# A change to a kernel

A Trainium2 kernel in Tile. Each change is traced through the code before it is run; then its result is given, and at the end why.

## The inputs

The reference program's inputs, by name, type and shape:

~~~text
x: float32 [16, 192, 64, 64]
L0_conv_ln1_w: float32 [192]
L0_conv_ln1_b: float32 [192]
L0_conv_in_proj_w: float32 [384, 192]
L0_conv_in_proj_b: float32 [384]
L0_conv_dw_k: float32 [192, 1, 3, 3]
L0_conv_le_k: float32 [192, 1, 3, 3]
L0_conv_decay_logits: float32 [4, 192]
L0_conv_mix_logits: float32 [4, 192]
L0_conv_input_scale: float32 [4, 192]
L0_conv_bn_w: float32 [192]
L0_conv_bn_b: float32 [192]
L0_conv_out_proj_w: float32 [192, 192]
L0_conv_out_proj_b: float32 [192]
L0_conv_ln2_w: float32 [192]
L0_conv_ln2_b: float32 [192]
L0_conv_fc1_w: float32 [768, 192]
L0_conv_fc1_b: float32 [768]
L0_conv_fc2_w: float32 [192, 768]
L0_conv_fc2_b: float32 [192]
L1_conv_w1: float32 [48, 192]
L1_conv_gamma: float32 [48]
L1_conv_beta: float32 [48]
L1_conv_running_mean: float32 [48]
L1_conv_running_var: float32 [48]
L1_conv_w2: float32 [1728, 48]
L1_conv_b2: float32 [1728]
L1_conv_bias: float32 [192]
~~~

## The kernel

This version passes the check below. Parts that the changes do not touch are left out, as marked.

~~~python
from contextlib import ExitStack
import concourse.bass as bass
import concourse.tile as tile
from concourse import mybir
from concourse.masks import make_identity
from concourse._compat import with_exitstack
F32 = mybir.dt.float32
AF = mybir.ActivationFunctionType
ALU = mybir.AluOpType
AX = mybir.AxisListType
PSUM = bass.MemoryType.PSUM
C = 192
HW = 64
NPIX = HW * HW
RW = HW + 2
CH = 512
HCH = CH // 2
CR = CH // HW
NCH = NPIX // CH
GR = 2 * CR
NG = HW // GR
NFC = 6
RED = 48
NTAP = 4
GC = 8
NCG = C // GC
BR = 16
NB = HW // BR
AR = CR // 2
PARTS = ((1, 2), (2, 9), (9, 16), (16, 21), (21, NCG))
(LN1W, LN1B, INB, GTB, DW, LE, DEC, MIX, ISC, BNW, BNB, OUTB, LN2W, LN2B, FC2B, BIAS, B2) = (
    0, 1, 2, 3, 4, 13, 22, 26, 30, 34, 35, 36, 37, 38, 39, 40, 41)
NPRM = 50
@with_exitstack
def conv_block_kernel(ctx: ExitStack, tc: tile.TileContext, x, prm, w_in, w_out, w_fc1, b_fc1, w_fc2, w1, bn1, w2, out):
# ... lines 36 to 38 left out
    n_half = n_img_all // 2
    xv = x.rearrange("b c h w -> b c (h w)")
    ov = out.rearrange("b c h w -> b c (h w)")
    HALF = (slice(0, 64), slice(64, 128))
    def stt(o, in0, scalar, in1, **kw):
        nc.vector.scalar_tensor_tensor(o, in0, scalar, in1, ALU.mult, ALU.add, **kw)
    def load_cls3(dst, src):
        v = src.rearrange("(t p) n -> p t n", p=64)
        nc.sync.dma_start(dst[0:64], v)
        nc.sync.dma_start(dst[64:128], v)
    cp = ctx.enter_context(tc.tile_pool(name="const", bufs=1))
    dram = ctx.enter_context(tc.tile_pool(name="dram", bufs=1, space=bass.MemoryType.DRAM))
    GE = 2 * GC * BR
    pg_d = [dram.tile([n_half, NB, 2 * HW, (hi - lo) * GE], F32, tag=f"pg_d{i}", name=f"pg_d{i}")
            for i, (lo, hi) in enumerate(PARTS)]
    mixed_d = dram.tile([n_half, NB, 2 * HW, NCG, GC * BR], F32, tag="mixed_d", name="mixed_d")
    dv_d = dram.tile([NCG, 3, 128, GC], F32, tag="dv_d", name="dv_d")
    lv_d = dram.tile([NCG, 2, 5, 128, GC // 2], F32, tag="lv_d", name="lv_d")
    pt3 = cp.tile([128, 3, NPRM], F32, tag="pt3", name="pt3")
    eps5 = cp.tile([128, 1], F32, tag="eps5", name="eps5")
    eps6 = cp.tile([128, 1], F32, tag="eps6", name="eps6")
    ident = cp.tile([128, 128], F32, tag="ident", name="ident")
    k2 = ctx.enter_context(tc.tile_pool(name="k2", bufs=1))
    wo = k2.tile([128, C], F32, tag="wo", name="wo")
    wo2 = k2.tile([128, C], F32, tag="wo2", name="wo2")
    wf1 = k2.tile([128, 3, NFC * 128], F32, tag="wf1", name="wf1")
    place = k2.tile([128, 5 * HW * (GC // 2)], F32, tag="place", name="place")
    wf2 = place[:, 0:NFC * C].rearrange("p (m c) -> p m c", m=NFC)
    bf1 = k2.tile([128, NFC], F32, tag="bf1", name="bf1")
    w1t = k2.tile([128, 3, RED], F32, tag="w1t", name="w1t")
    w2t = k2.tile([RED, NTAP, C], F32, tag="w2t", name="w2t")
    b1 = k2.tile([RED, 4], F32, tag="b1", name="b1")
    s1 = k2.tile([RED, 1], F32, tag="s1", name="s1")
    pv = k2.tile([128, 2, NPRM], F32, tag="pv", name="pv")
    mean64 = k2.tile([128, 64], F32, tag="mean64", name="mean64")
    def load_weights(k):
        if k == 0:
            nc.gpsimd.memset(mean64, 1.0 / C)
            nc.sync.dma_start(wo, w_out[0:128])
            for q in HALF:
                nc.sync.dma_start(wo2[q], w_out[128:C])
        elif k == 1:
            load_cls3(wf1, w_fc1)
        elif k == 2:
            nc.sync.dma_start(wf2, w_fc2.rearrange("(m p) c -> p m c", p=128))
        elif k == 3:
            nc.sync.dma_start(bf1, b_fc1)
            load_cls3(w1t, w1)
            nc.sync.dma_start(w2t, w2[:, 0:NTAP, :])
        else:
            nc.sync.dma_start(b1, bn1)
            nc.sync.dma_start(pv[:, 0], prm[0:128])
            for q in HALF:
                nc.sync.dma_start(pv[q, 1], prm[128:C])
    def squeeze_scale():
        nc.scalar.activation(s1, b1[:, 3:4], AF.Sqrt, bias=eps5[0:RED])
        nc.vector.reciprocal(s1, s1)
        nc.vector.tensor_mul(s1, s1, b1[:, 0:1])
    def hidden_bias(pb):
        for m in range(NFC):
            for t in range(3):
                nc.tensor.matmul(pb[:, m:m + 1], wf1[0:64, t, 128 * m:128 * m + 128],
                                 pt3[0:64, t, LN2B:LN2B + 1], start=(t == 0), stop=(t == 2))
        nc.vector.tensor_add(bf1, bf1, pb[:, 0:NFC])
    def scale_hidden(t):
        nc.scalar.activation(wf1[:, t], wf1[:, t], AF.Copy, scale=pt3[:, t, LN2W:LN2W + 1])
    n_blk = n_half * NB
    NPG = n_blk * GE
    lowp = ctx.enter_context(tc.tile_pool(name="low", bufs=1))
    low = lowp.tile([128, NPG + 5 * HW * (GC // 2)], F32, tag="low", name="low")
    pg_even = low[:, 0:NPG].rearrange("p (n k c j) -> p n k c j", k=2, c=GC, j=BR)
    lm_even = low[:, NPG:].rearrange("p (k m c) -> p k m c", k=5, m=HW)
    tiles3 = lambda a: a.rearrange("p (t n) -> p t n", t=3)
    y_low = low[:, 0:6 * CH].rearrange("p (t w e) -> p t w e", t=3, w=2)
    x2s = [tiles3(low[:, (6 + 3 * i) * CH:(9 + 3 * i) * CH]) for i in range(2)]
    mxs = [tiles3(low[:, (12 + 3 * i) * CH:(15 + 3 * i) * CH]) for i in range(2)]
    early = ExitStack()
    ce = early.enter_context(tc.tile_pool(name="early", bufs=1))
    ones = ce.tile([128, 128], F32, tag="ones", name="ones")
    bias_g = ce.tile([128, C], F32, tag="bias_g", name="bias_g")
    dec_b = ce.tile([128, 2, C // 2], F32, tag="dec_b", name="dec_b")
    bias_q = ce.tile([128, 3, C // 2], F32, tag="bias_q", name="bias_q")
    stats = ce.tile([128, C, 6], F32, tag="stats", name="stats")
    mask = ce.tile([128, 2, 1, HW], F32, tag="mask", name="mask")
    mats = [{"dm": ce.tile([128, 3, HW, GC], F32, tag=f"dm{i}", name=f"dm{i}")} for i in range(2)]
    mats[0]["lm"] = lm_even
    SB_ = 2 * 2 * C * BR
    mid = ce.tile([128, SB_], F32, tag="mid", name="mid")
    mats[1]["lm"] = mid[:, NPG:NPG + 5 * HW * (GC // 2)].rearrange("p (k m c) -> p k m c", k=5, m=HW)
    dev = mid[:, NPG + 5 * HW * (GC // 2):NPG + 5 * HW * (GC // 2) + 2 * C].rearrange("p (e c) -> p e c", e=2)
    lm_first = place.rearrange("p (k m c) -> p k m c", k=5, m=HW)
    lm_of = lambda g: lm_first if g == 1 else mats[g % 2]["lm"]
    bn_sc = cp.tile([128, 2], F32, tag="bn_sc", name="bn_sc")
    bn_bi = cp.tile([128, 2], F32, tag="bn_bi", name="bn_bi")
    mv = cp.tile([128, 2, 2], F32, tag="mv", name="mv")
    def load_dm(g):
        for i, q in enumerate(HALF):
            v = dv_d[g, :, 0:1, :]
            src = bass.AP(v.tensor, v.offset, [[GC, HW], [128 * GC, 3], [1, HW * GC]])
            (nc.sync, nc.gpsimd)[i].dma_start(mats[g % 2]["dm"][q].rearrange("p k m c -> p k (m c)"), src)
    def load_lm(g):
        n = GC // 2
        for i, q in enumerate(HALF):
            v = lv_d[g, i, :, 0:1, :]
            src = bass.AP(v.tensor, v.offset, [[n, HW], [128 * n, 5], [1, HW * n]])
            (nc.sync, nc.gpsimd)[i].dma_start(lm_of(g)[q].rearrange("p k m c -> p k (m c)"), src)
    def load_x2(n):
        p, c = divmod(n, NCH)
        lo, hi = c * CH, (c + 1) * CH
        for i, q in enumerate(HALF):
            nc.sync.dma_start(x2s[n % 2][q], xv[2 * p + i, :, lo:hi].rearrange("(t p) n -> p t n", p=64))
    LASTC = 32 - GC
    def load_y(n, y, queues, ts=(0, 1, 2), last=32):
        p, c = divmod(n, NCH)
        for t, q, i, c0 in ((0, slice(0, 128), 0, 0), (1, slice(0, 128), 1, 0), (2, HALF[0], 0, 128), (2, HALF[1], 1, 128)):
            if t in ts:
                nq = (q.stop - q.start) // 32
                ih, i8 = divmod(2 * p + i, n_half)
                v = mixed_d[i8, c // 2, HALF[ih]].rearrange("w g e -> w (g e)")[:, c0 * BR:(c0 + 32 * nq) * BR]
                for wh in range(2):
                    vw = v[32 * wh:32 * wh + 32].rearrange("w (q e) -> q w e", q=nq)
                    qd, k = (q, wh) if t < 2 else (HALF[wh], i)
                    if last < 32:
                        for b, ncb in ((0, 32), (1, last)):
                            p0 = qd.start + 32 * b
                            queues[0].dma_start(y[p0:p0 + 32, t, k, 0:ncb * BR], vw[b, :, 0:ncb * BR])
                    elif len(queues) == 1:
                        queues[0].dma_start(y[qd, t, k], vw)
                    else:
                        for b in range(nq):
                            p0 = qd.start + 32 * b
                            queues[b % 2].dma_start(y[p0:p0 + 32, t, k], vw[b])
    def turn_back(y, mx, half, t):
        kinds = ("p k (c j) -> p j k c", "p (r k w) -> p r k w") if t < 2 else ("p k (c j) -> p k j c", "p (k r w) -> p k r w")
        blocks = y[:, t].rearrange(kinds[0], j=BR)
        r = slice(half * CR, (half + 1) * CR)
        nc.vector.transpose(mx[:, t].rearrange(kinds[1], k=2, w=32), blocks[:, r] if t < 2 else blocks[:, :, r])
    ctx.enter_context(tc.manual_schedule(engines={
        mybir.EngineType.PE, mybir.EngineType.DVE, mybir.EngineType.Activation, mybir.EngineType.SP, mybir.EngineType.Pool}))
    with ExitStack() as stage:
        ka = stage.enter_context(tc.tile_pool(name="ka", bufs=1))
        wi = ka.tile([128, 3, NCG, 2, GC], F32, tag="wi", name="wi")
        lo = slice(0, 64)
        w0 = place[:, 0:NFC * C].rearrange("p (t n) -> p t n", t=3)
        room = wf1.rearrange("p t m -> p (t m)")
        cut = lambda p, at_, n: room[0:p, at_:at_ + n]
        dg = cut(64, 768, 576).rearrange("p (t k n) -> p t k n", t=3, k=3)
        lnb = cut(64, 1344, 384).rearrange("p (t n) -> p t n", t=3)
# ... lines 187 to 189 left out
        dec = ka.tile([64, 3, 4], F32, tag="dec", name="dec")
        gain = ka.tile([64, 3, 4], F32, tag="gain", name="gain")
        tmp = ka.tile([64, 3, 4], F32, tag="tmp", name="tmp")
        red = ka.tile([64, 3], F32, tag="red", name="red")
        bp = ka.tile([64, 3], F32, tag="bp", name="bp")
        sv = ka.tile([64, 3, 3, 3], F32, tag="sv", name="sv")
        ind = ka.tile([128, 3], F32, tag="ind", name="ind")
        gts = {}
        def bank():
            return psa.tile([128, CH], F32, tag="pb", name="pb")
# ... lines 200 to 212 left out
        def decays():
            nc.scalar.activation(dec, pt3[lo, :, DEC:DEC + 4], AF.Sigmoid)
            nc.vector.tensor_scalar(dec, dec, 0.05, 0.995, ALU.max, ALU.min)
            nc.scalar.activation(tmp, pt3[lo, :, ISC:ISC + 4], AF.Tanh)
            nc.vector.tensor_scalar_add(tmp, tmp, 1.0)
            nc.vector.tensor_reduce(red, pt3[lo, :, MIX:MIX + 4], AX.X, ALU.max)
            for t in range(3):
                nc.vector.tensor_scalar(gain[:, t], pt3[lo, t, MIX:MIX + 4], red[:, t:t + 1], None, ALU.subtract)
            nc.scalar.activation(gain, gain, AF.Exp)
        def gains():
            nc.vector.tensor_reduce(red, gain, AX.X, ALU.add)
            nc.vector.reciprocal(red, red)
            nc.vector.tensor_mul(gain, gain, tmp)
            nc.vector.tensor_scalar(tmp, dec, -1.0, 1.0, ALU.mult, ALU.add)
            nc.vector.tensor_mul(gain, gain, tmp)
            for t in range(3):
                nc.vector.tensor_scalar_mul(gain[:, t], gain[:, t], red[:, t:t + 1])
        def diagonals(t):
            for k, v in enumerate((pt3[lo, t, GTB:GTB + 1], dec[:, t, 2:3], dec[:, t, 3:4])):
                nc.vector.tensor_scalar_mul(dg[:, t, k], ident[lo, lo], v)
            nc.vector.tensor_scalar_mul(lnb[:, t], ones[lo], pt3[lo, t, LN1B:LN1B + 1])
        def gate_bias():
            pb = bank()
            for t in range(3):
                nc.tensor.matmul(pb[:, 0:C], lnb[:, t], w0[lo, t, C:2 * C], start=(t == 0), stop=False)
            for t in range(3):
                nc.tensor.matmul(pb[:, 64 * t:64 * t + 64], ones[lo], dg[:, t, 0], start=False, stop=(t == 2))
            nc.vector.tensor_copy(bias_g, pb[:, 0:C])
        def by_half(dst, src):
            for i, q in enumerate(HALF):
                nc.vector.tensor_copy(dst[q].rearrange("p (g c) -> p g c", c=GC // 2),
                                      src[q].rearrange("p (g i c) -> p g i c", i=2, c=GC // 2)[:, :, i])
        def decay_rows():
            pd = bank()[:, 0:2 * C].rearrange("p (k c) -> p k c", k=2)
            for t in range(3):
                for k in range(2):
                    nc.tensor.matmul(pd[:, k, 64 * t:64 * t + 64], ones[lo], dg[:, t, 1 + k],
                                     start=(t == 0 and k == 0), stop=(t == 2 and k == 1))
            for k in range(2):
                by_half(dec_b[:, k], pd[:, k])
        def projection_bias():
            pbp = bank()
            for t in range(3):
                for u in range(3):
                    nc.tensor.matmul(pbp[lo, t:t + 1], w0[lo, u, 64 * t:64 * t + 64], pt3[lo, u, LN1B:LN1B + 1],
                                     start=(u == 0), stop=(u == 2))
            nc.vector.tensor_add(bp, pbp[lo, 0:3], pt3[lo, :, INB])
            nc.vector.memset(ind, 1.0)
            nc.vector.tensor_add(ind[:, 1:2], ident[:, 63:64], ident[:, 127:128])
            nc.vector.tensor_add(ind[:, 2:3], ident[:, 0:1], ident[:, 64:65])
        def tap_sums(t):
            taps9 = pt3[lo, t, DW:DW + 9].rearrange("p (i j) -> p j i", j=3)
            for k, rr in enumerate((slice(0, 3), slice(1, 3), slice(0, 2))):
                nc.vector.tensor_reduce(sv[:, t, k, 1:3], taps9[:, 0::2, rr], AX.X, ALU.add)
                nc.vector.tensor_reduce(sv[:, t, k, 0:1], taps9[:, 1:2, rr], AX.X, ALU.add)
                nc.vector.tensor_add(sv[:, t, k, 0:1], sv[:, t, k, 0:1], sv[:, t, k, 1:2])
                nc.vector.tensor_add(sv[:, t, k, 0:1], sv[:, t, k, 0:1], sv[:, t, k, 2:3])
            nc.vector.tensor_scalar_mul(sv[:, t], sv[:, t], bp[:, t:t + 1])
            nc.vector.tensor_scalar_mul(sv[:, t, :, 1:3], sv[:, t, :, 1:3], -1.0)
        def columns():
            pi = bank()
            nc.tensor.transpose(pi[0:3, 0:128], ind, ident)
            nc.vector.tensor_copy(indt, pi[0:3, 0:128])
        def sums_across(k):
            pr = bank()
            for t in range(3):
                nc.tensor.transpose(pr[0:3, 64 * t:64 * t + 64], sv[:, t, k], ident[lo, lo])
            nc.vector.tensor_copy(svt, pr[0:3, 0:C])
        def conv_bias(k):
            pq = bank()
            nc.tensor.matmul(pq[:, 0:C], indt, svt, start=True, stop=True)
            by_half(bias_q[:, k], pq[:, 0:C])
        slot = lambda k: cut(64, 384 * (k % 2), 384).rearrange("p (t n) -> p t n", t=3)
        def vector(k):
            gv = slot(k)
            nc.vector.memset(gv, 0.0)
            if k < 3:
                nc.vector.tensor_copy(gv[:, :, 62:65], pt3[lo, :, DW + 3 * k:DW + 3 * k + 3])
            elif k < 6:
                le = pt3[lo, :, LE + 3 * (k - 3):LE + 3 * (k - 3) + 3]
                nc.vector.tensor_copy(gv[:, :, 62:65], le[:, :, ::-1])
            else:
                nc.vector.tensor_copy(gv[:, :, 63:64], gain[:, :, k - 4:k - 3])
        def runs(t):
            gv = slot(4)
            if t == 0:
                nc.vector.memset(imp, 0.0)
            for k, vec in ((0, gv[:, t, 63:127]), (1, gv[:, t, 63::-1])):
                run = cut(64, 1856 + 64 * k, 64)
                nc.vector.tensor_scalar_mul(dcol, ones[lo, 0:64], dec[:, t, k:k + 1])
                nc.vector.tensor_copy(imp[:, 0:1], gain[:, t, k:k + 1])
                nc.vector.tensor_tensor_scan(run, dcol, imp, 0.0, ALU.mult, ALU.add)
                nc.vector.tensor_add(vec, vec, run)
        def positions(k):
            pg = bank()
            for t in range(3):
                nc.tensor.transpose(pg[:, 64 * t:64 * t + 64], slot(k)[:, t], ident[lo, lo])
            gts[k] = ka.tile([128, C], F32, tag="gt", name="gt", bufs=4)
            nc.scalar.copy(gts[k], pg[:, 0:C])
        def store_vector(k, part):
            queue = (nc.sync, nc.gpsimd)[part % 2]
            if k < 3:
                n = NCG // 2
                queue.dma_start(dv_d[part * n:part * n + n, k].rearrange("g s c -> s g c"),
                                  gts[k].rearrange("s (g c) -> s g c", c=GC)[:, part * n:part * n + n])
            else:
                n = NCG // 4
                queue.dma_start(lv_d[part * n:part * n + n, :, k - 3].rearrange("g i s c -> s (g i) c"),
                                  gts[k].rearrange("s (g c) -> s g c", c=GC // 2)[:, 2 * part * n:2 * part * n + 2 * n])
        side = {}
        def beside(n, f, *args):
            side.setdefault(n, []).append((f, args))
# ... lines 325 to 352 left out
        xp = stage.enter_context(tc.tile_pool(name="xa", bufs=4))
        sp = stage.enter_context(tc.tile_pool(name="sa", bufs=2))
        stg = stage.enter_context(tc.tile_pool(name="stg", bufs=1))
        psa = stage.enter_context(tc.tile_pool(name="psa", bufs=1, space=PSUM))
        n_ac = n_pairs * NCH
        per = BR // AR
# ... lines 359 to 361 left out
        def load_a(n):
            blk, part = divmod(n, per)
            p, u = divmod(blk, 2)
            xa = xp.tile([128, 3, CH], F32, tag="xa", name="xa")
            for i, q in enumerate(HALF):
                for t in range(3):
                    (nc.sync, nc.gpsimd)[i].dma_start(
                        xa[q, t].rearrange("p (g n) -> p g n", n=128), xr[2 * p + i, u, :, t, part * AR:(part + 1) * AR])
            ast[n]["xa"] = xa
        def pixels(n, t, g):
            return ast[n]["xa"][:, t, g * 128:(g + 1) * 128]
        def turn(n):
            xt = psa.tile([128, 3, AR, 128], F32, tag="xt", name="ps_xt")
            for t in range(3):
                for g in range(AR):
                    nc.tensor.transpose(xt[:, t, g], pixels(n, t, g), ident)
            ast[n].update(xt=xt, st6=sp.tile([128, AR, 2, 6], F32, tag="st6", name="st6"),
                          mv=sp.tile([128, AR, 2, 2], F32, tag="mva", name="mva"))
        def variance(n, g):
            s = ast[n]
            for i, q in enumerate(HALF):
                nc.vector.bn_stats(s["st6"][:, g, i], s["xt"][:, :, g, q])
                nc.vector.bn_aggr(s["mv"][:, g, i], s["st6"][:, g, i])
        def deviation(n):
            rs = sp.tile([128, AR, 2], F32, tag="rsa", name="rsa")
            nc.scalar.activation(rs, ast[n]["mv"][:, :, :, 1], AF.Sqrt, bias=eps6)
            nc.vector.reciprocal(rs, rs)
            ast[n]["rs"] = rs
        def project(n):
            blk, part = divmod(n, per)
            if part == 0:
                if blk % 2:
                    both_i = mid.rearrange("p (i o j) -> p i o j", i=2, j=BR)
                else:
                    both_i = stg.tile([128, 2, 2 * C, BR], F32, tag="stg", name="stg")
                stag[blk] = [both_i[:, i] for i in range(2)]
            for g in range(AR):
                ps = [psa.tile([128, 2 * C], F32, tag=f"pj{i}", name=f"ps_pj{i}", bufs=2) for i in range(2)]
# ... lines 400 to 408 left out
        def each(blk):
            p, u = divmod(blk, 2)
            for i in range(2):
                ih, i8 = divmod(2 * p + i, n_half)
                for par, q in enumerate(HALF):
                    yield i, par, q, i8, 2 * u + par, HALF[ih]
        def store_first(blk):
            for i, par, q, i8, b, qh in each(blk):
                (nc.gpsimd, nc.sync)[par].dma_start(pg_even[qh, i8 * NB + b].rearrange("p k c j -> p (k c j)"),
                                                    stag[blk][i][q, 0:2 * GC].rearrange("p o j -> p (o j)"))
        def store(blk, d, queues):
            lo_, hi_ = PARTS[d]
            for i, par, q, i8, b, qh in each(blk):
                queues[par].dma_start(pg_d[d][i8, b, qh],
                                      stag[blk][i][q, lo_ * 2 * GC:hi_ * 2 * GC].rearrange("p o j -> p (o j)"))
        for dst, src in ((pt3, prm), (w0, w_in)):
# ... lines 425 to 466 left out
    with ExitStack() as stage:
        kb = stage.enter_context(tc.tile_pool(name="kb", bufs=1))
        pg_odd = [kb.tile([128, n_blk, 2, GC, BR], F32, tag="pg_o0", name="pg_o0"),
                  mid[:, 0:NPG].rearrange("p (n k c j) -> p n k c j", k=2, c=GC, j=BR)]
        wb = stage.enter_context(tc.tile_pool(name="wb", bufs=2))
        psb = stage.enter_context(tc.tile_pool(name="psb", bufs=2, space=PSUM))
# ... lines 473 to 475 left out
        bst = [dict() for _ in range(n_bp)]
        def load_pg(g, queue=nc.sync, i0=0, i1=n_half):
            s = grp[g]
            s["pg"] = pg_even if g % 3 == 0 else pg_odd[g % 3 - 1]
            if g:
                d = [lo_ <= g < hi_ for lo_, hi_ in PARTS].index(True)
                lo_ = (g - PARTS[d][0]) * GE
                queue.dma_start(s["pg"].rearrange("p n k c j -> p n (k c j)")[:, i0 * NB:i1 * NB],
                                pg_d[d][i0:i1, :, :, lo_:lo_ + GE].rearrange("i b p e -> p (i b) e"))
        def depthwise(k):
            g, c = divmod(k, hp_)
            s = grp[g]
            ps = psb.tile([128, 2, CH], F32, tag="d", name="ps_d", bufs=2)
            def part(di, src, dst, stop=False):
                for ih, q in enumerate(HALF):
                    for i, o in enumerate(HALF):
                        ch = c + hp_ * i
                        nc.tensor.matmul(dst(ps[o, ih]), mats[g % 2]["dm"][q, di + 1, :, ch], src(s["pg"][q, :, 0, ch]),
                                         start=(di == 0), stop=stop)
# ... lines 495 to 501 left out
            q = wb.tile([128, 2, CH], F32, tag="q", name="q", bufs=3)
# ... lines 503 to 507 left out
        def tables(k):
            bst[k]["tab"] = []
            for d in range(2):
                tab = wb.tile([128, 2 * CH], F32, tag=f"tab{d}", name=f"tab{d}")
                nc.scalar.activation(tab.rearrange("p (n h) -> p n h", h=HW), mask[:, d].broadcast_to([128, n_img_all, HW]),
                                     AF.Copy, scale=dec_b[:, d, k:k + 1])
                bst[k]["tab"].append(tab)
        def scans(k):
            q = bst[k]["q"].rearrange("p i n -> p (i n)")
            bst[k]["v"] = []
            for d in range(2):
                tab = bst[k]["tab"][d]
                v = wb.tile([128, 2, CH], F32, tag=f"v{d}", name=f"v{d}")
                vf = v.rearrange("p i n -> p (i n)")
                if d == 0:
                    nc.vector.tensor_tensor_scan(vf, tab, q, 0.0, ALU.mult, ALU.add)
                else:
                    nc.vector.tensor_tensor_scan(vf[:, ::-1], tab[:, ::-1], q[:, ::-1], 0.0, ALU.mult, ALU.add)
                bst[k]["v"].append(v)
        def lmul(k, m, src, dst, start, stop):
            g, c = divmod(k, hp_)
            for i, q in enumerate(HALF):
                for ih, o in enumerate(HALF):
                    nc.tensor.matmul(dst(bst[k]["ps"][i][o]), lm_of(g)[q, m, :, c], src(q, ih), start=start, stop=stop)
        def local(k):
            bst[k]["ps"] = [psb.tile([128, CH], F32, tag="l", name="ps_l", bufs=4) for _ in range(2)]
            img = lambda a: a.rearrange("p (n h) -> p n h", h=HW)
            q = bst[k]["q"]
            lmul(k, 1, lambda h, ih: q[h, ih], lambda a: a, True, False)
            lmul(k, 0, lambda h, ih: img(q[h, ih])[:, :, 0:HW - 1], lambda a: img(a)[:, :, 1:HW], False, False)
            lmul(k, 2, lambda h, ih: img(q[h, ih])[:, :, 1:HW], lambda a: img(a)[:, :, 0:HW - 1], False, False)
        def vertical(k):
            for d in range(2):
                lmul(k, 3 + d, lambda h, ih: bst[k]["v"][d][h, ih], lambda a: a, False, d == 1)
        def sigmoid(k):
            g, c = divmod(k, hp_)
            bst[k]["sg"] = []
            for i in range(2):
                ch = c + hp_ * i
                n = g * GC + ch
                sg = wb.tile([128, CH], F32, tag="sg", name="sg", bufs=2)
                nc.scalar.activation(sg.rearrange("p (i j b) -> p i j b", b=NB, j=BR),
                                     grp[g]["pg"][:, :, 1, ch].rearrange("p (i b) j -> p i j b", b=NB),
                                     AF.Sigmoid, bias=bias_g[:, n:n + 1])
                bst[k]["sg"].append(sg)
        def gate(k):
            g, c = divmod(k, hp_)
            s = grp[g]
            blocks = lambda a: a.rearrange("p (n j) -> p n j", j=BR)
            for i in range(2):
                ch = c + hp_ * i
                o = s["pg"][:, :, 0, ch]
                nc.vector.tensor_mul(o, blocks(bst[k]["ps"][i]), blocks(bst[k]["sg"][i]))
                nc.vector.bn_stats(stats[:, g * GC + ch], o)
            bst[k].clear()
            if c == hp_ - 1:
                if g == NCG - 1:
                    for i in range(2):
                        for wh in range(2):
                            w0_ = 32 * wh
                            (nc.sync, nc.gpsimd)[wh].dma_start(y_low[2 * w0_ + 32:2 * w0_ + 64, 2, i, LASTC * BR:],
                                                              s["pg"][w0_:w0_ + 32, i * NB, 0].rearrange("p c j -> p (c j)"))
                nc.gpsimd.dma_start(mixed_d[:, :, :, g].rearrange("i b p e -> p (i b) e"),
                                    s["pg"][:, :, 0].rearrange("p n c j -> p n (c j)"))
                s.clear()
        def moments(cls):
            chs = (slice(0, 128), slice(128, C))[cls]
            v = stats.rearrange("p c (e k) -> p k e c", k=3)
            return v[:, 1, :, chs], v[:, 2, :, chs], dev[:, :, chs]
        def spread(cls):
            means, sums2, dv = moments(cls)
            n = (128, C - 128)[cls]
            pm = psb.tile([128, CH], F32, tag="l", name="pm", bufs=4)
            for e in range(2):
                nc.tensor.matmul(pm[:, 0:n], ones, means[:, e], start=(e == 0), stop=(e == 1))
            nc.vector.scalar_tensor_tensor(dv, pm[:, 0:n].unsqueeze(1).broadcast_to([128, 2, n]), -1.0 / 256.0, means,
                                           ALU.mult, ALU.add)
            nc.vector.tensor_mul(dv, dv, dv)
            nc.vector.scalar_tensor_tensor(dv, sums2, 2.0 / (n_half * HW), dv, ALU.mult, ALU.add)
        def batch_norm(cls):
            means, _, dv = moments(cls)
            pq = psb.tile([128, CH], F32, tag="l", name="pq", bufs=4)
            for part in (slice(0, 128),) if cls == 0 else HALF:
                for j, src in enumerate((means, dv)):
                    for e in range(2):
                        nc.tensor.matmul(pq[part, j:j + 1], src[:, e], ones[:, 0:1], start=(e == 0), stop=(e == 1))
            nc.vector.tensor_scalar_mul(mv[:, cls], pq[:, 0:2], 1.0 / 256.0)
            sc, bi = bn_sc[:, cls:cls + 1], bn_bi[:, cls:cls + 1]
            nc.scalar.activation(sc, mv[:, cls, 1:2], AF.Sqrt, bias=eps5)
            nc.vector.reciprocal(sc, sc)
            nc.vector.tensor_mul(sc, sc, pv[:, cls, BNW:BNW + 1])
            nc.vector.tensor_mul(bi, sc, mv[:, cls, 0:1])
            nc.vector.tensor_sub(bi, pv[:, cls, BNB:BNB + 1], bi)
        load_pg(0)
        load_pg(1, nc.sync, 0, n_half - 2)
        load_pg(1, nc.gpsimd, n_half - 2, n_half)
        for d in range(1, len(PARTS)):
            store(blk, d, (nc.sync, nc.sync))
        load_pg(2)
        for k in range(-2, n_bp + 1):
            if 0 <= k + 1 < n_bp:
                tables(k + 1)
            if k >= 1:
                vertical(k - 1)
                gate(k - 1)
                g, c = divmod(k, hp_)
                if c == 0 and 0 < g < NCG - 1:
                    load_lm(g + 1)
                if c == 0 and g == 3:
                    load_weights(2)
                if c == 0 and g + 2 < NCG:
                    load_pg(g + 2)
                if c == hp_ - 2 and g + 2 < NCG:
                    load_dm(g + 2)
            if 0 <= k + 1 < n_bp:
                scans(k + 1)
            if k == -2:
                hidden_bias(psb.tile([128, CH], F32, tag="l", name="pb_h", bufs=4))
# ... lines 626 to 636 left out
            if k == n_bp - hp_:
                load_y(0, y_low, (nc.sync,), (0, 1))
                load_x2(0)
                load_x2(1)
            if k == n_bp - hp_ // 2:
                load_y(0, y_low, (nc.sync,), (2,), LASTC)
        turn_back(y_low, mxs[0], 0, 0)
        spread(1)
        turn_back(y_low, mxs[0], 0, 1)
        batch_norm(1)
        turn_back(y_low, mxs[0], 0, 2)
    early.close()
    k3 = ctx.enter_context(tc.tile_pool(name="k3", bufs=1))
    n_img = 2
    ximg = [k3.tile([128, 3, HW + 1, RW], F32, tag=f"ximg{i}", name=f"ximg{i}") for i in range(n_img)]
    def border(xi):
        nc.gpsimd.memset(xi[:, :, 0:1], 0.0)
        nc.gpsimd.memset(xi[:, :, :, 0:1], 0.0)
        nc.gpsimd.memset(xi[:, :, :, RW - 1:RW], 0.0)
    spare = ximg[1].rearrange("p t h w -> p (t h w)")
    ys = {n // 2: spare[:, (n - 2) * 3 * CH:n * 3 * CH].rearrange("p (t w e) -> p t w e", t=3, w=2) for n in range(2, NCH, 2)}
    ys[0] = y_low
    warm = k3.tile([128, 1], F32, tag="warm", name="warm")
    pool2 = k3.tile([128, 3, 2], F32, tag="pool2", name="pool2")
    hp2 = ctx.enter_context(tc.tile_pool(name="h2", bufs=2))
    wp = ctx.enter_context(tc.tile_pool(name="w2", bufs=1))
    op = ctx.enter_context(tc.tile_pool(name="o2", bufs=2))
    ps2 = ctx.enter_context(tc.tile_pool(name="ps2", bufs=1, space=PSUM))
    n_ch = n_pairs * NCH
    NPS = NFC // 2
    st = [dict() for _ in range(n_ch)]
    pst = [dict() for _ in range(n_pairs)]
    def both(ps, w, rhs, start, stop):
        for i, q in enumerate(HALF):
            nc.tensor.matmul(ps[q], w(i), rhs(i), start=start, stop=stop)
    def img_of(n):
        r = 1 + (n % NCH) * CR
        return ximg[(n // NCH) % n_img][:, :, r:r + CR, 1:1 + HW]
    def rows(a):
        return a.rearrange("p (h w) -> p h w", w=HW)
    def load(n):
        if n >= 2:
            load_x2(n)
        st[n].update(x2=x2s[n % 2])
    def load_mixed(n):
        if n % 2 == 0 and n >= NCH:
            ys[n // 2] = y_low
            load_y(n, y_low, (nc.sync,))
    def unmix(n):
        for t in range(3 if n else 0):
            turn_back(ys[n // 2], mxs[n % 2], n % 2, t)
        st[n].update(mx=mxs[n % 2])
    def bn_gelu(n):
        mx = st[n]["mx"]
        nc.scalar.activation(mx[:, 0:2], mx[:, 0:2], AF.Gelu, bias=bn_bi[:, 0:1], scale=bn_sc[:, 0:1])
        nc.scalar.activation(mx[:, 2], mx[:, 2], AF.Gelu, bias=bn_bi[:, 1:2], scale=bn_sc[:, 1:2])
    def products(n, t):
        if not -2 <= n < n_ch - 1:
            return
        ps = ps2.tile([128, 2, CH], F32, tag="f1", name="ps_o", bufs=2)
        pm, po = ps[:, :, HCH:CH], ps[:, :, 0:HCH]
        if t < 2:
            at(mean, n + 1, pm, ("sm", "sq")[t])
        at(out_proj, n + 2, t, po)
        if t == 0:
            at(center, n + 1, pm)
        if t == 1 and 0 <= n + 1 < n_ch:
            st[n + 1]["pw"] = pm
        at(residual, n + 2, t, po)
    cols = lambda a: a.rearrange("p r (k w) -> p r k w", k=2)
    def out_proj(n, t, ps):
        s = st[n]
        for wh, qr in enumerate(HALF):
            for i, q in enumerate(HALF):
                nc.tensor.matmul(ps[q, wh], wo2[qr, 64 * t:64 * t + 64], s["mx"][qr, 2, 256 * i:256 * i + 256],
                                 start=True, stop=False)
        for wh in range(2):
            for i, q in enumerate(HALF):
                nc.tensor.matmul(ps[q, wh].rearrange("p (r w) -> p r w", w=32), wo[:, 64 * t:64 * t + 64],
                                 cols(rows(s["mx"][:, i]))[:, :, wh], start=False, stop=True)
    def residual(n, t, ps):
        s, img = st[n], img_of(n)
        for wh in range(2):
            nc.vector.scalar_tensor_tensor(cols(img[:, t])[:, :, wh], ps[:, wh].rearrange("p (r w) -> p r w", w=32),
                                           pt3[:, t, OUTB:OUTB + 1], cols(rows(s["x2"][:, t]))[:, :, wh], ALU.add, ALU.add)
        if t == 1:
            s["sum"] = hp2.tile([128, 3, HCH], F32, tag="sm", name="sm", bufs=1)
            nc.vector.tensor_add(rows(s["sum"][:, 0:2].rearrange("p k n -> p (k n)")), img[:, 0], img[:, 1])
        if t == 2:
            sm = s["sum"]
            s["sm"] = [sm[:, j] for j in range(3)]
            sums(*(rows(sm[:, j]) for j in (0, 1, 2, 0, 1)), img[:, 2, 0:CR // 2], img[:, 2, CR // 2:CR])
    def sums(o0, o1, ox, a0, a1, b0, b1):
        lo, hi = HALF
        for o, a, b in ((o0[lo], a0[lo], b0[lo]), (ox[lo], a0[hi], b0[hi]), (ox[hi], a1[lo], b1[lo]), (o1[hi], a1[hi], b1[hi])):
            nc.vector.tensor_add(o, a, b)
    def mean(n, ps, what):
        s0, s1, sx = st[n][what]
        for k, kinds in enumerate(((s0, sx), (sx, s1))):
            for i, a in enumerate(kinds):
                nc.tensor.matmul(ps[HALF[i], k], mean64[HALF[k]], a[HALF[k]], start=True, stop=True)
    def center(n, pm):
        s, img = st[n], img_of(n)
        h = hp2.tile([128, 3, CH], F32, tag="h2", name="h2")
        hr = CR // 2
        for k in range(2):
            nc.vector.tensor_sub(h.rearrange("p t (h w) -> p t h w", w=HW)[:, :, k * hr:(k + 1) * hr], img[:, :, k * hr:(k + 1) * hr],
                                 rows(pm[:, k]).unsqueeze(1).broadcast_to([128, 3, hr, HW]))
        s.update(h=h)
    def squares(n):
        s = st[n]
        sq = wp.tile([128, 3, CH], F32, tag="sq2", name="sq2")
        nc.scalar.activation(sq, s["h"], AF.Square)
        nc.vector.tensor_add(sq[:, 0], sq[:, 0], sq[:, 1])
        v = sq.rearrange("p t (k n) -> p t k n", k=2)
        sums(v[:, 0, 0], v[:, 0, 1], v[:, 1, 0], v[:, 0, 0], v[:, 0, 1], v[:, 2, 0], v[:, 2, 1])
        s.update(sq=(v[:, 0, 0], v[:, 0, 1], v[:, 1, 0]))
    def normalize(n):
        s = st[n]
        rs = hp2.tile([128, CH], F32, tag="rs2", name="rs2", bufs=1)
        nc.scalar.activation(rs.rearrange("p (k n) -> p k n", k=2), s["pw"], AF.Sqrt, bias=eps6)
        nc.scalar.activation(warm, eps6, AF.Gelu)
        nc.vector.reciprocal(rs, rs)
        nc.vector.tensor_mul(s["h"], s["h"], rs.unsqueeze(1).broadcast_to([128, 3, CH]))
    def first(n, k):
        s = st[n]
        s["gl", k] = []
        for m in (2 * k, 2 * k + 1):
            pf = ps2.tile([128, 2, CH], F32, tag="f1", name="ps_f1", bufs=2)
            for t in range(3):
                for i, q in enumerate(HALF):
                    for j, o in enumerate(HALF):
                        m0 = 128 * m + 64 * j
                        nc.tensor.matmul(pf[o, i], wf1[q, t, m0:m0 + 64], s["h"][q, t], start=(t == 0), stop=(t == 2))
            gl = wp.tile([128, 2, CH], F32, tag="gl", name="gl", bufs=4)
            nc.scalar.activation(gl, pf, AF.Gelu, bias=bf1[:, m:m + 1])
            s["gl", k].append(gl)
    def second(n, k):
        s = st[n]
        if k == 0:
            s["po"] = [ps2.tile([128, CH], F32, tag="f2", name="ps_f2", bufs=3) for _ in range(3)]
        for j, gl in enumerate(s.pop(("gl", k))):
            m = 2 * k + j
            for t in range(3):
                both(s["po"][t], lambda i: wf2[:, m, 64 * t:64 * t + 64], lambda i: gl[:, i], m == 0, m == NFC - 1)
    def final(n):
        p, c = divmod(n, NCH)
        if c == 0:
            pst[p]["sums"] = hp2.tile([128, 3, NCH], F32, tag="sums", name="sums")
        img = img_of(n)
        for t in range(3):
            nc.vector.scalar_tensor_tensor(img[:, t], rows(st[n]["po"][t]), pt3[:, t, FC2B:FC2B + 1], img[:, t],
                                           ALU.add, ALU.add, accum_out=pst[p]["sums"][:, t, c:c + 1])
        st[n].clear()
    def pooled(p):
        s = pst[p]
        pool = hp2.tile([128, 3], F32, tag="pool", name="pool")
        nc.vector.tensor_reduce(pool, s["sums"], AX.X, ALU.add)
        for i, q in enumerate(HALF):
            nc.vector.tensor_scalar_mul(pool2[q, :, i], pool[q], 1.0 / NPIX)
    def squeeze(p):
        s = pst[p]
        pt = ps2.tile([128, CH], F32, tag="a", name="ps_t")
        for t in range(3):
            nc.tensor.matmul(pt[0:RED, 0:2], w1t[:, t], pool2[:, t], start=(t == 0), stop=(t == 2))
        red = hp2.tile([RED, 2], F32, tag="red2", name="red2")
        nc.vector.tensor_scalar(red, pt[0:RED, 0:2], b1[:, 2:3], s1, ALU.subtract, ALU.mult)
        nc.vector.tensor_scalar(red, red, b1[:, 1:2], 0.0, ALU.add, ALU.max)
        s["red"] = red
    def excite(p):
        s = pst[p]
        pk = ps2.tile([128, 3, NTAP, 1], F32, tag="a", name="ps_k")
        for t in range(3):
            for k in range(NTAP):
                both(pk[:, t, k], lambda i: w2t[:, k, 64 * t:64 * t + 64], lambda i: s["red"][:, i:i + 1], True, True)
        taps = hp2.tile([128, 3, NTAP], F32, tag="taps", name="taps")
        nc.vector.tensor_add(taps, pk[:, :, :, 0], pt3[:, :, B2:B2 + NTAP])
        s["taps"] = taps
    def dynamic(p, g, t):
        xi, taps, r = ximg[p % n_img], pst[p]["taps"], g * GR
        o = op.tile([128, GR, HW], F32, tag="o", name="o")
        for k in range(NTAP):
            src = xi[:, t, r + k // 3:r + k // 3 + GR, k % 3:k % 3 + HW]
            w = taps[:, t, k:k + 1]
            if k == 0:
                nc.scalar.activation(o, src, AF.Identity, bias=pt3[:, t, BIAS:BIAS + 1], scale=w)
            else:
                stt(o, src, w, o)
        for i, q in enumerate(HALF):
            nc.gpsimd.dma_start(ov[2 * p + i, 64 * t:64 * t + 64, r * HW:(r + GR) * HW], o[q].rearrange("p h w -> p (h w)"))
    def dynamic_last(p, g, t, dg, queues=(nc.gpsimd, nc.sync)):
        xi, taps, r = ximg[p % n_img], pst[p]["taps"], g * GR
        o = wp.tile([128, GR, HW], F32, tag="gl", name="ol", bufs=4)
        src = lambda k, r0, nr: xi[:, t, r0 + k // 3:r0 + k // 3 + nr, k % 3:k % 3 + HW]
        if dg is None:
            for k in range(NTAP):
                w = taps[:, t, k:k + 1]
                if k == 0:
                    nc.scalar.activation(o, src(k, r, GR), AF.Identity, bias=pt3[:, t, BIAS:BIAS + 1], scale=w)
                else:
                    stt(o, src(k, r, GR), w, o)
        else:
            ps = ps2.tile([128, 2, CH], F32, tag="f1", name="ps_d", bufs=2)
            for k in range(NTAP):
                for i, q in enumerate(HALF):
                    for h in range(2):
                        nc.tensor.matmul(rows(ps[HALF[h], i]), dg[q, k, q], src(k, r + h * CR, CR)[q],
                                         start=(k == 0), stop=(k == NTAP - 1))
            nc.scalar.activation(o.rearrange("p h w -> p (h w)"), ps.rearrange("p k n -> p (k n)"), AF.Identity,
                                 bias=pt3[:, t, BIAS:BIAS + 1])
        for i in range(2):
            if dg is None:
                nc.sync.dma_start(ov[2 * p + i, 64 * t:64 * t + 64, r * HW:(r + GR) * HW], o[HALF[i]].rearrange("p h w -> p (h w)"))
            for h in range(2 if dg is not None else 0):
                r0 = r + h * CR
                queues[h].dma_start(ov[2 * p + i, 64 * t:64 * t + 64, r0 * HW:(r0 + CR) * HW],
                                                  o[HALF[h], i * CR:(i + 1) * CR].rearrange("p h w -> p (h w)"))
    def at(f, n, *a):
        if n is not None and 0 <= n < n_ch:
            f(n, *a)
    pieces = []
    def piece():
        if pieces:
            dynamic(*pieces.pop(0))
    for n in range(-3, n_ch + 1):
        ended = (n - 1) // NCH if n >= NCH and (n - 1) % NCH == NCH - 1 else None
        if n + 5 < NCH and (n + 5) % 2 == 0:
            load_y(n + 5, ys[(n + 5) // 2], (nc.sync, nc.gpsimd) if n == -3 else (nc.gpsimd,))
        if n == -3:
            border(ximg[0])
        if n == 0:
            nc.vector.memset(pool2, 0.0)
        if n == NCH - 3:
            border(ximg[1])
        early_, late_ = (n + 3, None) if n != -1 else (None, 2)
        at(load, n + 3)
        at(unmix, early_)
        at(load_mixed, n + 4)
        at(first, n, 0)
        at(bn_gelu, early_)
        products(n, 0)
        piece()
        at(squares, n + 1)
        at(second, n - 1, NPS - 1)
        at(final, n - 1)
        if ended is not None:
            pooled(ended)
        at(first, n, 1)
        products(n, 1)
        if ended is not None:
            squeeze(ended)
        at(second, n, 0)
        piece()
        at(normalize, n + 1)
        at(first, n, 2)
        if ended is not None:
            excite(ended)
            if ended < n_pairs - 1:
                pieces += [(ended, g, t) for g in range(NG) for t in range(3)]
        products(n, 2)
        at(second, n, 1)
        at(unmix, late_)
        at(bn_gelu, late_)
    last = n_pairs - 1
    def taps_on_diagonals(j):
        dg = mxs[j].rearrange("p t n -> p (t n)")[:, 0:NTAP * 128].rearrange("p (k m) -> p k m", k=NTAP)
        for k in range(NTAP):
            nc.vector.tensor_scalar_mul(dg[:, k], ident, pst[last]["taps"][:, 2 - j, k:k + 1])
        return dg
    dg2 = taps_on_diagonals(0)
    dynamic_last(last, 0, 0, None)
    dg1 = taps_on_diagonals(1)
    dynamic_last(last, 1, 0, None)
    dynamic_last(last, 0, 2, dg2)
    dynamic_last(last, 1, 2, dg2)
    dynamic_last(last, 2, 0, None)
    dynamic_last(last, 2, 2, dg2)
    dynamic_last(last, 3, 0, None)
    dynamic_last(last, 3, 2, dg2)
    dynamic_last(last, 0, 1, None)
    for g in range(1, NG):
        dynamic_last(last, g, 1, dg1, (nc.scalar, nc.sync))
def _layout(i):
    import numpy as np
    f = {k: np.asarray(v) for k, v in i.items()}
    p0, p1 = "L0_conv_", "L1_conv_"
    col = lambda v: v.reshape(C, -1)
    prm = [f[p0 + "ln1_w"], f[p0 + "ln1_b"], f[p0 + "in_proj_b"][:C], f[p0 + "in_proj_b"][C:], f[p0 + "dw_k"],
           f[p0 + "le_k"], f[p0 + "decay_logits"].T, f[p0 + "mix_logits"].T, f[p0 + "input_scale"].T, f[p0 + "bn_w"],
# ... lines 926 to 938 left out
    }
    return {k: np.ascontiguousarray(v) for k, v in laid.items()}
def kernel(**inputs):
    import concourse.bacc as _bacc
    from concourse.bass_utils import run_bass_kernel_spmd as _run
    nc = _bacc.Bacc("TRN2", target_bir_lowering=False, num_devices=1)
    arrays, args = {}, []
    for name, a in _layout(inputs).items():
        arrays[f"in_{name}_dram"] = a
        args.append(nc.dram_tensor(f"in_{name}_dram", a.shape, mybir.dt.from_np(a.dtype), kind="ExternalInput").ap())
    args.append(nc.dram_tensor("out_0_dram", inputs["x"].shape, F32, kind="ExternalOutput").ap())
    with tile.TileContext(nc) as tc:
        conv_block_kernel(tc, *args)
    r = _run(nc, [arrays], core_ids=[0])
    return r.results[0]["out_0_dram"]
~~~

## The check

Each version is built for the chip and then run in the instruction-level simulator with its race detector on. The run must end, and the outputs must be finite and agree with the reference within bounds. A version can fail by a data race, a semaphore race, a deadlock, NaN or inf, wrong values, a read of memory that it has not written, or a refusal by the build. The simulator fills memory that was never written with NaN and refuses most reads of bytes that still belong to an earlier tile. Tile gives a tile its slot at its first write; tiles of one tag take their slots in the order in which the code first writes them, while other ready work may be reordered; a deadlock over slots is found when the kernel is built.

## Change 1, to the kernel above

~~~diff
--- before.py
+++ after.py
@@ -114,6 +114,8 @@
     mxs = [tiles3(low[:, (12 + 3 * i) * CH:(15 + 3 * i) * CH]) for i in range(2)]
     early = ExitStack()
     ce = early.enter_context(tc.tile_pool(name="early", bufs=1))
+    SB_ = 2 * 2 * C * BR
+    mid = ce.tile([128, SB_], F32, tag="mid", name="mid")
     ones = ce.tile([128, 128], F32, tag="ones", name="ones")
     bias_g = ce.tile([128, C], F32, tag="bias_g", name="bias_g")
     dec_b = ce.tile([128, 2, C // 2], F32, tag="dec_b", name="dec_b")
@@ -122,8 +124,6 @@
     mask = ce.tile([128, 2, 1, HW], F32, tag="mask", name="mask")
     mats = [{"dm": ce.tile([128, 3, HW, GC], F32, tag=f"dm{i}", name=f"dm{i}")} for i in range(2)]
     mats[0]["lm"] = lm_even
-    SB_ = 2 * 2 * C * BR
-    mid = ce.tile([128, SB_], F32, tag="mid", name="mid")
     mats[1]["lm"] = mid[:, NPG:NPG + 5 * HW * (GC // 2)].rearrange("p (k m c) -> p k m c", k=5, m=HW)
     dev = mid[:, NPG + 5 * HW * (GC // 2):NPG + 5 * HW * (GC // 2) + 2 * C].rearrange("p (e c) -> p e c", e=2)
     lm_first = place.rearrange("p (k m c) -> p k m c", k=5, m=HW)
@@ -567,8 +567,10 @@
                             w0_ = 32 * wh
                             (nc.sync, nc.gpsimd)[wh].dma_start(y_low[2 * w0_ + 32:2 * w0_ + 64, 2, i, LASTC * BR:],
                                                               s["pg"][w0_:w0_ + 32, i * NB, 0].rearrange("p c j -> p (c j)"))
-                nc.gpsimd.dma_start(mixed_d[:, :, :, g].rearrange("i b p e -> p (i b) e"),
-                                    s["pg"][:, :, 0].rearrange("p n c j -> p n (c j)"))
+                parts = ((nc.gpsimd, 0, n_half),) if g < NCG - 1 else ((nc.sync, 0, n_half // 2), (nc.gpsimd, n_half // 2, n_half))
+                for queue, i0, i1 in parts:
+                    queue.dma_start(mixed_d[i0:i1, :, :, g].rearrange("i b p e -> p (i b) e"),
+                                    s["pg"][:, i0 * NB:i1 * NB, 0].rearrange("p n c j -> p n (c j)"))
                 s.clear()
         def moments(cls):
             chs = (slice(0, 128), slice(128, C))[cls]
@@ -648,7 +650,7 @@
     early.close()
     k3 = ctx.enter_context(tc.tile_pool(name="k3", bufs=1))
     n_img = 2
-    ximg = [k3.tile([128, 3, HW + 1, RW], F32, tag=f"ximg{i}", name=f"ximg{i}") for i in range(n_img)]
+    ximg = [k3.tile([128, 3, HW + 1, RW], F32, tag=f"ximg{i}", name=f"ximg{i}") for i in (1, 0)][::-1]
     def border(xi):
         nc.gpsimd.memset(xi[:, :, 0:1], 0.0)
         nc.gpsimd.memset(xi[:, :, :, 0:1], 0.0)
@@ -706,19 +708,31 @@
     cols = lambda a: a.rearrange("p r (k w) -> p r k w", k=2)
     def out_proj(n, t, ps):
         s = st[n]
+        if n == 0:
+            out_columns(n, t, ps, True)
+            out_quarters(n, t, ps, False)
+        else:
+            out_quarters(n, t, ps, True)
+            out_columns(n, t, ps, False)
+    def out_quarters(n, t, ps, first_):
+        s = st[n]
         for wh, qr in enumerate(HALF):
             for i, q in enumerate(HALF):
                 nc.tensor.matmul(ps[q, wh], wo2[qr, 64 * t:64 * t + 64], s["mx"][qr, 2, 256 * i:256 * i + 256],
-                                 start=True, stop=False)
+                                 start=first_, stop=not first_)
+    def out_columns(n, t, ps, first_):
+        s = st[n]
         for wh in range(2):
             for i, q in enumerate(HALF):
                 nc.tensor.matmul(ps[q, wh].rearrange("p (r w) -> p r w", w=32), wo[:, 64 * t:64 * t + 64],
-                                 cols(rows(s["mx"][:, i]))[:, :, wh], start=False, stop=True)
+                                 cols(rows(s["mx"][:, i]))[:, :, wh], start=first_, stop=not first_)
     def residual(n, t, ps):
         s, img = st[n], img_of(n)
         for wh in range(2):
             nc.vector.scalar_tensor_tensor(cols(img[:, t])[:, :, wh], ps[:, wh].rearrange("p (r w) -> p r w", w=32),
                                            pt3[:, t, OUTB:OUTB + 1], cols(rows(s["x2"][:, t]))[:, :, wh], ALU.add, ALU.add)
+        if n == 0:
+            return
         if t == 1:
             s["sum"] = hp2.tile([128, 3, HCH], F32, tag="sm", name="sm", bufs=1)
             nc.vector.tensor_add(rows(s["sum"][:, 0:2].rearrange("p k n -> p (k n)")), img[:, 0], img[:, 1])
@@ -735,6 +749,9 @@
         for k, kinds in enumerate(((s0, sx), (sx, s1))):
             for i, a in enumerate(kinds):
                 nc.tensor.matmul(ps[HALF[i], k], mean64[HALF[k]], a[HALF[k]], start=True, stop=True)
+    def mean_part(n, pm, t, k, src):
+        for i, q in enumerate(HALF):
+            nc.tensor.matmul(pm[q, k], mean64[q], src[q], start=(t == 0 and k == 0), stop=(t == 2 and k == 1))
     def center(n, pm):
         s, img = st[n], img_of(n)
         h = hp2.tile([128, 3, CH], F32, tag="h2", name="h2")
@@ -805,12 +822,16 @@
         s["red"] = red
     def excite(p):
         s = pst[p]
-        pk = ps2.tile([128, 3, NTAP, 1], F32, tag="a", name="ps_k")
-        for t in range(3):
+        pk = ps2.tile([128, 2, NTAP, 2], F32, tag="a", name="ps_k")
+        for b in range(2):
             for k in range(NTAP):
-                both(pk[:, t, k], lambda i: w2t[:, k, 64 * t:64 * t + 64], lambda i: s["red"][:, i:i + 1], True, True)
+                nc.tensor.matmul(pk[:, b, k], w2t[:, k, 64 * b:64 * b + 128], s["red"], start=True, stop=True)
         taps = hp2.tile([128, 3, NTAP], F32, tag="taps", name="taps")
-        nc.vector.tensor_add(taps, pk[:, :, :, 0], pt3[:, :, B2:B2 + NTAP])
+        b2 = pt3[:, :, B2:B2 + NTAP]
+        lo, hi = HALF
+        for o, t, q, b, i in ((lo, slice(0, 2), lo, slice(0, 2), 0), (hi, slice(1, 3), hi, slice(0, 2), 1),
+                              (lo, slice(2, 3), hi, slice(1, 2), 0), (hi, slice(0, 1), lo, slice(0, 1), 1)):
+            nc.vector.tensor_add(taps[o, t], pk[q, b, :, i], b2[q, t])
         s["taps"] = taps
     def dynamic(p, g, t):
         xi, taps, r = ximg[p % n_img], pst[p]["taps"], g * GR
@@ -858,22 +879,74 @@
     def piece():
         if pieces:
             dynamic(*pieces.pop(0))
-    for n in range(-3, n_ch + 1):
+    def out_alone(n, t):
+        ps = ps2.tile([128, 2, CH], F32, tag="f1", name="ps_o", bufs=2)
+        out_proj(n, t, ps[:, :, 0:HCH])
+        residual(n, t, ps[:, :, 0:HCH])
+    def one_bank():
+        return ps2.tile([128, 2, HCH], F32, tag="a", name="ps_m")
+    load_y(2, ys[1], (nc.sync, nc.gpsimd))
+    border(ximg[0])
+    nc.vector.memset(pool2, 0.0)
+    for n in range(2):
+        load(n)
+        unmix(n)
+        bn_gelu(n)
+    hr = CR // 2
+    halves = [slice(k * hr, (k + 1) * hr) for k in range(2)]
+    img0, pm = img_of(0), one_bank()
+    for t in range(3):
+        out_alone(0, t)
+        if t:
+            for k in range(2):
+                mean_part(0, pm, t - 1, k, img0[:, t - 1, halves[k]])
+    for k in range(2):
+        mean_part(0, pm, 2, k, img0[:, 2, halves[k]])
+    center(0, pm)
+    load(2)
+    sq0 = wp.tile([128, 3, CH], F32, tag="sq2", name="sq2").rearrange("p t (k n) -> p k t n", k=2)
+    for k in range(2):
+        nc.scalar.activation(sq0[:, k], st[0]["h"].rearrange("p t (k n) -> p k t n", k=2)[:, k], AF.Square)
+    nc.scalar.activation(warm, eps6, AF.Sqrt)
+    out_alone(1, 0)
+    out_alone(1, 1)
+    pw = one_bank()
+    for k in range(2):
+        for t in range(3):
+            mean_part(0, pw, t, k, sq0[:, k, t])
+    st[0]["pw"] = pw
+    normalize(0)
+    load_y(4, ys[2], (nc.gpsimd,))
+    out_alone(1, 2)
+    first(0, 0)
+    pm = one_bank()
+    mean(1, pm, "sm")
+    unmix(2)
+    center(1, pm)
+    bn_gelu(2)
+    squares(1)
+    load(3)
+    first(0, 1)
+    unmix(3)
+    out_alone(2, 0)
+    second(0, 0)
+    bn_gelu(3)
+    products(0, 1)
+    normalize(1)
+    first(0, 2)
+    products(0, 2)
+    second(0, 1)
+    for n in range(1, n_ch + 1):
         ended = (n - 1) // NCH if n >= NCH and (n - 1) % NCH == NCH - 1 else None
-        if n + 5 < NCH and (n + 5) % 2 == 0:
-            load_y(n + 5, ys[(n + 5) // 2], (nc.sync, nc.gpsimd) if n == -3 else (nc.gpsimd,))
-        if n == -3:
-            border(ximg[0])
-        if n == 0:
-            nc.vector.memset(pool2, 0.0)
+        if n == 1:
+            load_y(6, ys[3], (nc.gpsimd,))
         if n == NCH - 3:
             border(ximg[1])
-        early_, late_ = (n + 3, None) if n != -1 else (None, 2)
         at(load, n + 3)
-        at(unmix, early_)
+        at(unmix, n + 3)
         at(load_mixed, n + 4)
         at(first, n, 0)
-        at(bn_gelu, early_)
+        at(bn_gelu, n + 3)
         products(n, 0)
         piece()
         at(squares, n + 1)
@@ -895,8 +968,6 @@
                 pieces += [(ended, g, t) for g in range(NG) for t in range(3)]
         products(n, 2)
         at(second, n, 1)
-        at(unmix, late_)
-        at(bn_gelu, late_)
     last = n_pairs - 1
     def taps_on_diagonals(j):
         dg = mxs[j].rearrange("p t n -> p (t n)")[:, 0:NTAP * 128].rearrange("p (k m) -> p k m", k=NTAP)
~~~

### Trace

1. Hunks in order.
- H1/H2: `mid` is allocated first in pool `early`; same shape.
- H3: the store to `mixed_d` for g = NCG-1 is split into two DMAs (sync, gpsimd) by image halves.
- H4: `ximg` tiles are created in order 1, 0; the list order stays [ximg0, ximg1].
- H5: `out_proj` is split; for n == 0 `out_columns` starts the group and `out_quarters` stops it. Tag `f1`.
- H6: `residual` returns early for n == 0, so there is no `sm` tile.
- H7: `mean_part` accumulates `mean64[q]` times `src[q]` into `pm[q, k]`, one start per q.
- H8: `excite` uses 128-column weights, `pk` [128,2,4,2] on tag `a`, and four adds across halves.
- H9: trips -3..0 are unrolled by hand, with `one_bank()` on tag `a`; the loop starts at 1.
- H10: the late `unmix`/`bn_gelu` calls are dropped.

2. H1, H2, H4 move addresses only, and pool sizes are unchanged. `spare` still views ximg1. For H3, i0:i1 pairs with blocks i0*NB:i1*NB. The two ranges cover 0..n_half when joined and are disjoint in `mixed_d`.

3. H5, n == 0. `ps[q, wh]` lies in bank wh of a [128,2,512] tile, columns 0:256. Each bank × half gets one start (`out_columns`, K=128) and one accumulate (`out_quarters`, rows `HALF[wh]`). A row tile writes only its own bank wh, so rows 0:64 go to bank 0 and rows 64:128 to bank 1. The sum is the same as in the other order.

4. H7, written-bits. `pm` is [128,2,256] fp32 = 2 KiB, one bank. Calls run t=0 (k=0,1), then t=1, then t=2. At (t0,k0), q=lo starts and clears quadrants 0-1, and q=hi starts and clears quadrants 2-3. (t0,k1) has no start, finds columns 256:512 clear and overwrites. Later trips add. For `pw` the order is k outer, t inner: (k0,t0) starts, (k1,t0) overwrites cleared columns, (k1,t2) stops. The `out_alone` starts in between hit `f1` banks. The value is 1/C summed over 3×64 channels, and both halves hold their own image, as `center` expects.

5. H7, row tiles in one bank. Does `mean_part` put two row tiles in one bank? q=lo reads rows 0:64 and writes `pm[0:64, k]`. q=hi reads rows 64:128 and writes `pm[64:128, k]`. That is the same bank from different row tiles, but on quadrants 0-1 against 2-3. The Trainium skill, PSUM — Partial Sum Buffer, quotes AWS that different row tiles cannot use one bank at once. Its measured collision is per bank × quadrant. With disjoint quadrants this access is doubtful but not certain to fail.

6. The call `mean(1, pm, "sm")` with `pm = one_bank()`. The unchanged line is `nc.tensor.matmul(ps[HALF[i], k], mean64[HALF[k]], a[HALF[k]], start=True, stop=True)`. The four matmuls are:
- (k0,i0): rows 0:64, partitions 0:64, columns 0:256.
- (k0,i1): rows 0:64, partitions 64:128, columns 0:256.
- (k1,i0): rows 64:128, partitions 0:64, columns 256:512.
- (k1,i1): rows 64:128, partitions 64:128, columns 256:512.

In `products`, `pm = ps[:, :, HCH:CH]` of a two-bank tile, so k selects the bank and each row tile has a bank of its own. That is why the code crosses `s0, sx, s1`. In `one_bank()`, k selects only a column half of the same 2 KiB bank.

7. Following step 6. (k0,i0) from row tile 0 and (k1,i0) from row tile 64 both write quadrants 0-1 of the `a` bank. (k0,i1) and (k1,i0) are back to back from different row tiles, and (k0,i1) and (k1,i1) share quadrants 2-3. The Trainium skill, PSUM — Partial Sum Buffer, states that two TensorE writes from different row tiles of one tiling mode into one bank × quadrant raise the collision error at four or more fp32 columns; here there are 256. The Trainium skill, TensorE: Matmul & The Clock Gate, says matmuls in distinct row groups run concurrently, starting a few ns apart. All four are PE instructions on disjoint bytes, with only queue order between them and no semaphore. The values themselves would be right, since each matmul starts and stops alone and a start clears bits, not data. The bank conflict remains.

8. Prologue reads and writers. `load(0)` and `load(1)` only bind `x2s`, loaded earlier by `load_x2`. `unmix(0)` does no transposes; `unmix(1)` reads `y_low` half 1. `load(2)` overwrites `x2s[0]` after the three `residual(0, t)`. `unmix(2)` reads `ys[1]` from `load_y(2)` and overwrites `mxs[0]` after `out_alone(0, 2)`. `load(3)` and `unmix(3)` follow `out_alone(1, 2)`. `residual(1,1)` allocates `sm` and `residual(1,2)` sets `s["sm"]` before `mean(1)`. `sq0` is fully written by two activations.

9. Chunk 2. `out_alone(2,0)`, `products(0,1)` and `products(0,2)` cover t = 0,1,2. `products(0,1)` also runs mean(1,"sq") after `squares(1)` and sets `st[1]["pw"]` before `normalize(1)`. In trip n=1, load(4) and unmix(4) follow chunk 2's readers, `ys[2]` comes from `load_y(4)`, and `products(1,0)` runs mean(2,"sm") and out_proj(3,0). `load_y(6)` precedes unmix(6) at n=3. `border(ximg[1])` at n=5 follows unmix(7) at n=4.

10. Slots. On tag `a` (bufs 1), `pm` is read by `center(0)`, then `pw` by `normalize(0)`, then `pm` by `center(1)`. Each reader is written before the next first write. `h2` (bufs 2) holds chunks 0 and 1; chunk 2 is allocated at n=1, after `first(0, 2)`. `gl` has at most 4 live tiles, because `second(0,0)` precedes `first(0,2)`. PSUM takes 4 + 3 + 1 = 8 banks, with `a` still 2 KiB. No cycle forms.

11. H8. `pk[:, b, k]` holds channels 64b..64b+127 for both images. Image 0 takes t=0,1 from `pk[lo, b]` and t=2 from `pk[hi, 1]`. Image 1 takes t=1,2 from `pk[hi, b]` (channels 64..127 and 128..191) and t=0 from `pk[lo, 0]`. Both inputs start on q, only one input is in PSUM, and the output half differs as it does in `sums`. That `pt3` is equal on both halves depends on the load in lines left out. All eight matmuls use the same row tile.

12. Weighing. Data flow, slots and `excite` close. The first doubtful access is `mean_part(0, pm, ...)`, with two row tiles in one bank on disjoint quadrants. The firm one is `mean(1, pm, "sm")` on `one_bank()`, with two row tiles in the same bank × quadrant and nothing between them but queue order. Either way the class is a PSUM bank conflict. The forecast is a data race reported in the prologue; a refusal at build time is the lesser alternative.

Verdict before the run: it fails with a data race (chance of passing: 22 in 100).

### Result

The version failed with a data race.

~~~text
PsumBankConflict: PSUM bank conflict (core 0): PE WRITE(ps_m_12498) and the earlier PE WRITE(ps_m_12498) both use PSUM bank 0, partitions 0-31, and nothing orders them: the earlier instruction is PE instruction #6336 and engine PE is only synchronized with PE instructions through #6311. PSUM collision: two Tensor Engine matmuls from different row tiles (stationary operands at SBUF partitions 0 and 64, tiling mode 64x64) write the same PSUM bank quadrant (partitions 0-63 and 0-63) without ordering. The PE array runs different row tiles of one tiling mode concurrently; on trn2 this is NRT error 1004 (PSUM_COLLISION) at 4 or more fp32 columns per matmul and silently wrong sums at 1-2 columns.
Prior Instruction I-12499 :  PE Matmult wait:S[DVE_49]>=2105 out=[dt.float32@ps_m_12498_set:[[512, 64], [1, 256]]] in=[dt.float32@sm_12425_set:[[768, 64], [1, 256]], dt.float32@mean64_85_set:[[64, 64], [1, 64]]] start_tensor_calc=True stop_tensor_calc=True tile_size=(64, 64) tile_position=(0, 0)  update:S[PE_49]++1
Current Instruction I-12501 :  PE Matmult wait:S[DVE_49]>=2107 out=[dt.float32@ps_m_12498_set+256:[[512, 64], [1, 256]]] in=[dt.float32@sm_12425_set+49664:[[768, 64], [1, 256]], dt.float32@mean64_85_set+4096:[[64, 64], [1, 64]]] start_tensor_calc=True stop_tensor_calc=True tile_size=(64, 64) tile_position=(64, 0)  update:S[PE_49]++1
~~~

## Trying a fix

Step 7 already found this fault. I-12499 is its (k0,i0), position (0, 0); I-12501 is (k1,i0), position (64, 0), at `ps_m_12498_set+256`. Both use bank 0, partitions 0-63, set off by `pm = one_bank()` before `mean(1, pm, "sm")`. A repair can give each `k` its own bank.

~~~diff
--- before.py
+++ after.py
@@ -920,5 +920,5 @@
     out_alone(1, 2)
     first(0, 0)
-    pm = one_bank()
+    pm = ps2.tile([128, 2, CH], F32, tag="f1", name="ps_m", bufs=2)[:, :, HCH:CH]
     mean(1, pm, "sm")
     unmix(2)
~~~

In a `[128, 2, CH]` tile `k` selects the bank, so stationary rows 0:64 write one bank and rows 64:128 the other, as in `products`. Tag `f1` keeps two slots of two banks. The new tile follows the two of `first(0, 0)` and is read by `center(1, pm)` before `first(0, 1)`, so no slot cycle is expected. The `mean_part` calls keep their row tiles on disjoint quadrants and ran earlier without a report. Later prologue steps and `excite` remain untested. Chance of passing: 84 in 100.

The patched version passed the check.

The run confirms that the row tiles of `mean(1, pm, "sm")` no longer meet in a bank; the patched version was not run on a chip. The patch cures the fault and adds no wait between the matmuls. It gives up one use of tag `a`: `pm` now takes an `f1` slot until `center(1, pm)` has read it, so a tile of `first(0, 1)` must wait for that. No other printed call passes `one_bank()` to `mean`. No hunk was tested alone.

## Why change 1 failed

The rule comes from the message and agrees with the PSUM page named in step 7: two row tiles of one tiling mode must not write one bank × quadrant unordered.

Before the change, `products` handed `mean` the slice `ps[:, :, HCH:CH]` of a [128, 2, CH] tile, so each row tile had its own bank.

A chip would be harmed too: that page measures error 1004 at four or more fp32 columns, and these matmuls write 256 (not run on a chip).

The trace in hindsight. The forecast was right, and steps 6 and 7 decided it. Step 5's doubt over `mean_part` is settled for the checker only: the patched version keeps those calls on `one_bank()`, with two row tiles in one bank on disjoint quadrants. For the chip it stays open, because the PSUM page quotes AWS per bank and measures per bank × quadrant. Step 11 rested on the left-out load of `pt3`. The patched version keeps the `excite` and `out_proj` changes that steps 3 and 11 argue for, and passed with them.

To carry over. When a helper that issues matmuls from different row tiles is handed a new PSUM tile, recount which index selects the bank. A [128, 2, 256] fp32 tile is one bank, so two row tiles writing the same partitions share a bank × quadrant.
